# A change to a kernel

A Trainium2 kernel in raw Bass. Each change is traced through the code before it is run; then its result is given, and at the end why.

## The inputs

From the reference program:

~~~python
kernel_name = 'mk_sandwich_d2_jaxref_r8_f2f84b'
~~~

The reference program's inputs, by name, type and shape:

~~~text
L0_attn_x: float32 [4, 512, 256]
L0_attn_W_qkv: float32 [256, 768]
L0_attn_b_qkv: float32 [768]
L0_attn_W_out: float32 [256, 256]
L0_attn_b_out: float32 [256]
L0_ffn_Wr: float32 [32, 256]
L0_ffn_br: float32 [32]
L0_ffn_W1: float32 [32, 128, 256]
L0_ffn_W2: float32 [32, 256, 128]
L0_ffn_Ws1: float32 [256, 256]
L0_ffn_Ws2: float32 [256, 256]
L1_attn_W_attn: float32 [256, 768]
L1_attn_W_proj: float32 [256, 256]
L1_attn_lambda_q1: float32 [256]
L1_attn_lambda_k1: float32 [256]
L1_attn_lambda_q2: float32 [256]
L1_attn_lambda_k2: float32 [256]
L1_ffn_ln_w: float32 [256]
L1_ffn_ff_ln_w: float32 [256]
L1_ffn_wq: float32 [256, 2048]
L1_ffn_wk: float32 [256, 512]
L1_ffn_wv: float32 [256, 512]
L1_ffn_wo: float32 [2048, 256]
L1_ffn_gate_w: float32 [256, 8]
L1_ffn_w1: float32 [8, 256, 896]
L1_ffn_w3: float32 [8, 256, 896]
L1_ffn_w2: float32 [8, 896, 256]
~~~

## The kernel

This version passes the check below. Parts that the changes do not touch are left out, as marked.

~~~python
from contextlib import ExitStack
import concourse.bass as bass
from concourse import mybir
F32 = mybir.dt.float32
F32R = mybir.dt.float32r
BF16 = mybir.dt.bfloat16
U32 = mybir.dt.uint32
I32 = mybir.dt.int32
ALU = mybir.AluOpType
ACT = mybir.ActivationFunctionType
AX = mybir.AxisListType
P = 128
B, S, D = 4, 512, 256
KT = D // P
NQ = S // P
# ... lines 16 to 30 left out
class Core:
    def __init__(self, nc, ctx):
# ... lines 33 to 35 left out
        self.identb = self.sb("identb", [P, P], BF16)
        self.causal = self.sb("causal", [P, P], BF16)
        self.mhalf = self.sb("mhalf", [P, NQ], F32)
        self.bank = [ctx.enter_context(nc.psum_tensor(f"bank{i}", [P, 512], F32)) for i in range(8)]
    def sb(self, name, shape, dt):
        return self.ctx.enter_context(self.nc.sbuf_tensor(name, shape, dt))
# ... lines 42 to 50 left out
def hold(eng, spare):
    eng.sem_inc(spare, 1)
class Norm:
    def __init__(self, c, ctx, name):
        nc = c.nc
        def sb(n, shape):
            return ctx.enter_context(nc.sbuf_tensor(f"{name}_{n}", shape, F32))
# ... lines 58 to 91 left out
def load_constants(c, a, iota, before):
    nc = c.nc
    x_in, mask_in, cast = c.sem("x_in"), c.sem("mask_in"), c.sem("cast")
    with ExitStack() as ctx:
        mask = ctx.enter_context(nc.sbuf_tensor("mask", [P, P], F32))
        block = nc.Block()
        with block:
            @block.sync
            def _(sp):
                sp.dma_start(c.ident[:, :], a["ident"]).then_inc(mask_in, 16)
                sp.dma_start(mask[:, :], a["causal"]).then_inc(mask_in, 16)
# ... lines 103 to 107 left out
            def _(v):
                v.wait_ge(mask_in, 64)
                nc.vector.tensor_copy(c.identb[:, :], c.ident[:, :]).then_inc(cast, 1)
                nc.vector.tensor_copy(c.causal[:, :], mask[:, :]).then_inc(cast, 1)
# ... lines 112 to 114 left out
def narrow_projection(c, name, w_qk, w_v, b_qk, b_v, lambdas, q_parts, k_parts, vals):
    nc = c.nc
    with ExitStack() as ctx:
        def sb(n, shape, dt=F32):
            return ctx.enter_context(nc.sbuf_tensor(f"{name}_{n}", shape, dt))
# ... lines 120 to 136 left out
        tr, ps, pv = c.bank[0:2], c.bank[2:6], c.bank[6:8]
# ... lines 138 to 143 left out
        with block:
            @block.sync
            def _(sp):
                sp.sem_inc(parts_free, 1)
# ... lines 148 to 155 left out
                with sp.Fori(0, B) as b:
# ... lines 157 to 161 left out
                    sp.sem_inc(parts_free, 1)
# ... lines 163 to 223 left out
            @block.scalar
            def _(a):
                if lambdas is not None:
                    a.wait_ge(lam_sem, 2)
                    nc.scalar.activation(lam_ex[:, 2:4], lam_ex[:, 0:2], ACT.Exp).then_inc(lam_exp, 1)
                def keep_hT(b):
                    for k in range(KT):
                        a.wait_ge(tr_done, b * KT + k + 3)
                        if k == 0:
                            a.wait_ge(v_done, b * 2 + 2)
                        nc.scalar.copy(hT[:, k, :], tr[k][:, :]).then_inc(hT_ready, 1)
                def group(b, last):
                    for cc in range(4):
                        if cc == 0:
                            a.wait_ge(parts_free, b + 1)
                        a.wait_ge(xp_ready, b * 4 + cc + 5)
                        nc.scalar.copy(parts[:, cc, 0, :], xp[:, cc, :]).then_inc(hi_ready, 1)
                    if not last:
                        keep_hT(b + 1)
                    for cc in range(4):
                        a.wait_ge(r1_ready, b * 4 + cc + 1)
                        nc.scalar.copy(parts[:, cc, 1, :], r1[:, cc, :]).then_inc(mid_ready, 1)
                keep_hT(0)
                with a.Fori(0, B - 1) as b:
                    group(b, False)
                group(B - 1, True)
            @block.tensor
            def _(pe):
                def turn(b):
                    for k in range(KT):
                        for q in range(NQ):
                            if k == 0:
                                pe.wait_ge(h_ready, b * NQ + q + 1)
                            mm = nc.tensor.transpose(tr[k][:, q * P:(q + 1) * P], h[:, q, k * P:(k + 1) * P], c.ident[:, :])
                        mm.then_inc(tr_done, 1)
                def group(b, last):
                    pe.wait_ge(hT_ready, b * KT + KT)
                    for cc in range(4):
                        pe.wait_ge(xp_ready, b * 4 + cc + 1)
                        for k in range(KT):
                            mm = nc.tensor.matmul(ps[cc][:, :], wqk[:, k, cc * P:(cc + 1) * P], hT[:, k, :],
                                                  start=(k == 0), stop=(k == KT - 1))
                        mm.then_inc(qk_done, 1)
                    for q in range(NQ):
                        if q % 2 == 0:
                            pe.wait_ge(v_kept, b * 4 + q + 2)
                        for k in range(KT):
                            mm = nc.tensor.matmul(pv[q // 2][:, (q % 2) * D:(q % 2 + 1) * D], hT[:, k, q * P:(q + 1) * P],
                                                  wv[:, k, :], start=(k == 0), stop=(k == KT - 1))
                        if q % 2:
                            mm.then_inc(v_done, 1)
                    if not last:
                        turn(b + 1)
                pe.sem_inc(tr_done, KT)
                pe.sem_inc(v_done, 2)
                pe.sem_inc(xp_ready, 4)
                pe.sem_inc(v_kept, 4)
                pe.wait_ge(w_in, 16 * n_w)
                turn(0)
                with pe.Fori(0, B - 1) as b:
                    group(b, False)
                group(B - 1, True)
def grouped_attention(c, name, q_src, k_src, vals, out):
    nc = c.nc
    width = [(qt + 1) * P for qt in range(NQ)]
    STEPS = B * H
    PRODUCTS = [(0, 0), (0, 1), (1, 0)]
    with ExitStack() as ctx:
        def sb(n, shape, d=F32):
            return ctx.enter_context(nc.sbuf_tensor(f"{name}_{n}", shape, d))
        def sem(n):
            return c.sem(f"{name}_{n}")
        qs = [sb(f"q{s}", [P, 4, S]) for s in range(2)]
        ks = [sb(f"k{s}", [P, 1, S]) for s in range(2)]
        probs = [sb(f"probs{i}", [P, NQ, S]) for i in range(2)]
        pT = [[sb(f"pT{i}_{part}", [P, NQ, S], F32R) for part in ("high", "low")] for i in range(2)]
        vq = [[sb(f"v{i}_{part}", [P, NQ, GD], F32R) for part in ("high", "low")] for i in range(2)]
        nmax, rsum, rinv = sb("nmax", [P, 8, NQ]), sb("rsum", [P, 8, NQ]), sb("rinv", [P, 8, NQ])
        o_slot = [sb(f"o{i}", [P, S]) for i in range(2)]
        loaded = [sem("loaded0"), sem("loaded1")]
# ... lines 304 to 316 stand in the diff
            def _(sp):
                def load_quad(quad, s):
                    for dst, src in ((qs[s], q_src), (ks[s], k_src)):
                        sp.dma_start(dst[:, :, :], src[bass.ds(quad, 1), :, :, :].rearrange("a p u s -> p (a u) s")
                                     ).then_inc(loaded[s], 16)
                def store(n, j):
                    sp.wait_ge(o_ready, n + 3)
                    sp.dma_start(out[bass.ds(n, 1), :, :].rearrange("a p s -> p (a s)"), o_slot[j % 2][:, :]).then_inc(o_free[j % 2], 16)
                for s in range(2):
                    load_quad(s, s)
                    sp.sem_inc(o_free[s], 16)
                with sp.Fori(1, 8) as m:
                    for j in range(8):
                        store(8 * m + (j - 8), j)
                        if j in (2, 6):
                            s = j // 4
                            sp.wait_ge(scores_done, 32 * m + (16 * s - 16))
                            load_quad(2 * m + s, s)
                for j in range(8):
                    store(56 + j, j)
                for i in range(2):
                    sp.wait_ge(o_free[i], 16 * (STEPS // 2 + 1))
            @block.tensor
            def _(pe):
                def scores(m, j, qt):
# ... lines 342 to 353 stand in the diff
                    for i, (x, y) in enumerate(PRODUCTS):
                        mm = nc.tensor.matmul(obank[j % 2][:, kt * P:S], vq[s][x][:, kt, :], pT[j % 2][y][:, kt, kt * P:S],
                                              start=(kt == 0 and i == 0), stop=(kt == NQ - 1 and i == 2))
                    if kt == NQ - 1:
                        mm.then_inc(pv_done, 1)
                def step(m, j, following, before):
                    n = 8 * m + j
                    for qt in range(NQ):
                        if qt < NQ - 1:
                            pe.wait_ge(scaled, (NQ - 1) * n + qt + 1)
                        else:
# ... lines 365 to 371 stand in the diff
                            scores(*following, qt)
                        if before and qt:
# ... lines 374 to 380 stand in the diff
                for j in range(8):
                    step(0, j, back(0, j, -1), (0, j - 1) if j else None)
                with pe.Fori(1, 7) as m:
                    for j in range(8):
                        step(m, j, back(m, j, -1), back(m, j, 1))
                for j in range(8):
                    step(7, j, (7, j + 1) if j < 7 else None, back(7, j, 1))
                for kt in range(NQ):
                    values(7, 7, kt)
            @block.scalar
# ... lines 391 to 398 stand in the diff
                    hold(a, spare)
                    nc.scalar.copy(vq[s][0][:, :, :], vals[:, bass.ds(quad, 1), :, :].rearrange("p a k d -> p (a k) d")).then_inc(v_high, 1)
                def step(m, j, first, last):
                    n = 8 * m + j
                    for qt in range(NQ):
                        a.wait_ge(turned, NQ * n + qt + 1)
                        nc.scalar.copy(by_key(pT[j % 2][0], qt), turned_tile(qt)).then_inc(high_ready, 1)
                        if qt == 0:
                            a.wait_ge(rinv_ready, NQ * n + NQ)
                            tile = probs[j % 2][:, NQ - 1, :]
# ... lines 409 to 414 stand in the diff
                        high_values(2 * m + 2, 0, 8 * m + 4)
                high_values(0, 0, None)
                for qt in range(NQ):
                    exponentials(0, 0, qt)
                for j in range(8):
                    step(0, j, True, False)
                with a.Fori(1, 7) as m:
                    for j in range(8):
# ... lines 423 to 428 stand in the diff
                    for j in range(8):
                        for qt in range(NQ - 1):
                            g.wait_ge(rinv_ready, NQ * (8 * m + j) + qt + 1)
                            hold(g, spare)
                            tile = probs[j % 2][:, qt, 0:width[qt]]
                            g.tensor_scalar(tile, tile, rinv[:, j, qt:qt + 1], None, ALU.mult).then_inc(scaled, 1)
            @block.vector
# ... lines 436 to 442 stand in the diff
                    nc.vector.reciprocal(rinv[:, j, qt:qt + 1], rsum[:, j, qt:qt + 1]).then_inc(rinv_ready, 1)
                def low_values(quad, s):
# ... lines 445 to 454 stand in the diff
                            negated_max(*back(m, j, -1), qt)
                        v.wait_ge(high_ready, NQ * (8 * m + j) + qt + 1)
                        nc.vector.tensor_tensor(by_key(pT[j % 2][1], qt), turned_tile(qt), by_key(pT[j % 2][0], qt),
# ... lines 458 to 465 stand in the diff
                        low_values(2 * m + 2, 0)
                for qt in range(NQ):
                    negated_max(0, 0, qt)
                for qt in range(NQ):
                    reciprocal(0, 0, qt)
                low_values(0, 0)
                for j in range(8):
                    step(0, j, True, False)
                with v.Fori(1, 7) as m:
                    for j in range(8):
# ... lines 476 to 483 stand in the diff
    HEADS = B * H
    VW = 32
    def keys(qt):
        return (qt + 1) * P if causal else S
    def first_query(kt):
        return kt * P if causal else 0
    with ExitStack() as ctx:
        def sb(n, shape, d=F32):
            return ctx.enter_context(nc.sbuf_tensor(f"{name}_{n}", shape, d))
        def sem(n):
            return c.sem(f"{name}_{n}")
        qs = [sb(f"q{s}", [P, 4, S], BF16) for s in range(4)]
        ks = [sb(f"k{s}", [P, 4, S], BF16) for s in range(4)]
        probs = [sb(f"probs{i}", [P, NQ, S]) for i in range(2)]
        nmax = sb("nmax", [P, 8, NQ])
        rest = sb("rest", [P, 8, NQ])
        mparts = sb("mparts", [P, NQ, P], BF16)
        mT = [sb(f"mT{i}", [P, S], BF16) for i in range(2)]
        vq = [sb(f"vq{i}", [P, 4, NQ, VW]) for i in range(4)]
        pick_f = sb("pick_f", [P, 8])
        pick = sb("pick", [P, 8, P], BF16)
        oT = sb("oT", [P, S])
        rinv = sb("rinv", [P, NQ, 4])
        loaded = [sem(f"loaded{s}") for s in range(4)]
        rows_done, max_ready, split, max_turned, mT_ready = (
            sem(n) for n in ("rows", "max", "split", "max_turned", "mT"))
        cols_done, exp_done, pv_done, quad_done, oT_ready, o_turned, rinv_ready, o_ready, pick_ready = (
            sem(n) for n in ("cols", "exp", "pv", "quad", "oT", "o_turned", "rinv", "o", "pick"))
        spare, zeroed, held = sem("carry"), sem("zeroed"), sem("held")
        cbank, rbank, obank, mbank = c.bank[0:2], c.bank[2:4], c.bank[4:6], c.bank[6]
        def in_turn(b, h):
            return b + h // H, h % H
        block = nc.Block()
        with block:
            @block.sync
            def _(sp):
                def load_quad(quad, s):
                    for j in range(8):
                        for dst, src, part in ((qs[s], q_parts, Q_PART[j]), (ks[s], k_parts, K_PART[j])):
                            sp.dma_start(dst[16 * j:16 * (j + 1), :, :],
                                         src[part, bass.ds(quad, 1), :, :].rearrange("a (u d) s -> d (a u) s", d=HD)
                                         ).then_inc(loaded[s], 16)
                for s in range(4):
                    load_quad(s, s)
                with sp.Fori(1, B) as b:
                    for s in range(4):
                        sp.wait_ge(cols_done, b * (NQ * H) + (4 * NQ * (s + 1) - NQ * H))
                        load_quad(4 * b + s, s)
            @block.tensor
            def _(pe):
                def rows(b, h, qt):
                    s, u, w = h // 4, h % 4, keys(qt)
                    if u == 0 and qt == 0:
                        pe.wait_ge(loaded[s], (b + 1) * 256)
                    pe.wait_ge(max_ready, NQ * (H * b + h) + qt + 1)
                    mm = nc.tensor.matmul(rbank[qt % 2][:, 0:w], qs[s][:, u, qt * P:(qt + 1) * P], ks[s][:, u, 0:w],
                                          start=True, stop=not causal)
                    if causal:
                        mm = nc.tensor.matmul(rbank[qt % 2][:, w - P:w], c.identb[:, :], c.causal[:, :], start=False, stop=True)
                    mm.then_inc(rows_done, 1)
                def turn_maxima():
                    for qt in range(NQ):
                        mm = nc.tensor.matmul(mbank[:, qt * P:(qt + 1) * P], mparts[:, qt, :], c.identb[:, :],
                                              start=True, stop=True)
                    mm.then_inc(max_turned, 1)
                def cols(b, h, kt):
                    s, u, g, lo = h // 4, h % 4, h // 8, first_query(kt)
                    if h % 8 == 0 and kt == 0:
                        pe.wait_ge(mT_ready, 2 * b + g + 1)
                    dst = cbank[kt % 2]
                    nc.tensor.matmul(dst[:, lo:S], ks[s][:, u, kt * P:(kt + 1) * P], qs[s][:, u, lo:S], start=True, stop=False)
                    if causal:
                        nc.tensor.matmul(dst[:, lo:lo + P], c.causal[:, :], c.identb[:, :], start=False, stop=False)
                    nc.tensor.matmul(dst[:, lo:S], pick[:, h % 8, :], mT[g][:, lo:S], start=False, stop=True
                                     ).then_inc(cols_done, 1)
                def values(b, h, kt):
                    u, lo = h % 4, first_query(kt)
                    if u == 0 and kt == 0:
                        pe.wait_ge(held, 4 * b + h // 4 + 1)
                        pe.wait_ge(o_ready, 4 * b + h // 4 + 1)
                    mm = nc.tensor.matmul(obank[h // 4 % 2][VW * u:VW * (u + 1), lo:S], vq[h // 4][:, u, kt, :], probs[h % 2][:, kt, lo:S],
                                          start=(kt == 0), stop=(kt == NQ - 1))
                    if kt == NQ - 1:
                        mm.then_inc(pv_done, 1)
                def turn_quad(b, quad):
                    pe.wait_ge(oT_ready, 4 * b + quad + 1)
                    for qt in range(NQ):
                        mm = nc.tensor.transpose(obank[quad % 2][:, qt * P:(qt + 1) * P], oT[:, qt * P:(qt + 1) * P], c.ident[:, :])
                    mm.then_inc(o_turned, 1)
                def step(b, h, last):
                    for kt in range(NQ):
                        pe.wait_ge(exp_done, NQ * (H * b + h) + kt + 1)
                        if not (last and h == H - 1 and kt >= 2):
                            cols(*in_turn(b, h + (kt + 2) // NQ), (kt + 2) % NQ)
                        if not (last and h + LEAD >= H):
                            rows(*in_turn(b, h + LEAD), kt)
                        values(b, h, kt)
                        if h % 4 == 0 and h and kt == 1:
                            turn_quad(b, h // 4 - 1)
                        if h % 8 == 6 and kt == 3 and not (last and h == H - 2):
# ... lines 584 to 587 left out
                pe.sem_inc(max_ready, 2)
                pe.sem_inc(o_ready, 2)
                pe.sem_inc(max_turned, 1)
# ... lines 591 to 604 left out
            def _(a):
                def keep_maxima(b, g):
                    a.wait_ge(max_turned, 2 * b + g + 2)
                    nc.scalar.copy(mT[g][:, :], mbank[:, :]).then_inc(mT_ready, 1)
                def step(b, h, last):
                    for kt in range(NQ):
                        a.wait_ge(cols_done, NQ * (H * b + h) + kt + 1)
                        if kt == 0:
                            a.wait_ge(pv_done, H * b + h + 1)
                        lo = first_query(kt)
                        nc.scalar.activation(probs[h % 2][:, kt, lo:S], cbank[kt % 2][:, lo:S], ACT.Exp).then_inc(exp_done, 1)
                        if h % 8 == 7 and kt == 0 and not (last and h == H - 1):
                            keep_maxima(*((b, 1) if h < 8 else (b + 1, 0)))
                a.sem_inc(pv_done, 2)
# ... lines 619 to 625 left out
            def _(g):
# ... lines 627 to 632 left out
                def split_maxima(n):
# ... lines 634 to 636 left out
                    g.tensor_copy(part(0), nmax[:, :, :]).then_inc(split, 1)
                    g.wait_ge(split, n * 4 + 1)
                    g.tensor_tensor(rest[:, :, :], nmax[:, :, :], part(0), ALU.subtract).then_inc(split, 1)
# ... lines 640 to 644 left out
                def hold_values(b, quad):
                    g.wait_ge(pv_done, H * b + (1 if quad < 2 else 4))
# ... lines 647 to 654 left out
            def _(v):
                def maxima(b, h, qt, first=False):
                    if h % 8 == 0 and qt == 0 and not first:
                        v.wait_ge(split, 8 * b + 4 * (h // 8) - 2)
                    v.wait_ge(rows_done, NQ * (H * b + h) + qt + 1)
                    nc.vector.tensor_reduce(nmax[:, h % 8, qt:qt + 1], rbank[qt % 2][:, 0:keys(qt)], AX.X, ALU.max,
                                            negate=True).then_inc(max_ready, 1)
                def keep_quad(b, quad):
                    v.wait_ge(pv_done, H * b + 4 * quad + 6)
                    nc.vector.tensor_copy(oT[:, :], obank[quad % 2][:, :]).then_inc(oT_ready, 1)
                def divide_quad(b, quad):
                    v.wait_ge(o_turned, 4 * b + quad + 1)
                    o = obank[quad % 2][:, :].rearrange("p (q u w) -> p q u w", q=NQ, w=VW)
# ... lines 668 to 670 left out
                    nc.vector.tensor_tensor(dst,
                                            o[:, :, :, 0:HD], rinv[:, :, :].unsqueeze(3).to_broadcast([P, NQ, 4, HD]),
                                            ALU.mult).then_inc(o_ready, 1)
# ... lines 674 to 685 left out
                nc.vector.tensor_reduce(pick_f[:, :], c.ident[:, 0:24].rearrange("p (t j) -> p j t", t=3), AX.X,
# ... lines 687 to 697 left out
def narrow_output(c, name, attended, w_out, bias, factor):
    nc = c.nc
    with ExitStack() as ctx:
        def sb(n, shape):
            return ctx.enter_context(nc.sbuf_tensor(f"{name}_{n}", shape, F32))
# ... lines 703 to 708 left out
        w_in, o_ready, tr_done, oT_ready, y_done, y_ready, t_ready, x_ready, spare = (
            sem(n) for n in ("w_in", "o_ready", "tr_done", "oT_ready", "y_done", "y_ready", "t_ready", "x_ready", "spare"))
        tr, py = c.bank[0:2], c.bank[2:4]
        n_w = 1 + (bias is not None)
        block = nc.Block()
        with block:
# ... lines 715 to 720 left out
            def _(g):
                def keep_o(b):
                    g.wait_ge(tr_done, b * KT + KT)
                    hold(g, spare)
                    g.tensor_copy(o[:, :, :], attended[:, bass.ds(b * NQ, NQ), :]).then_inc(o_ready, 1)
# ... lines 726 to 731 left out
            def _(pe):
                def turn(b):
                    pe.wait_ge(o_ready, b + 1)
# ... lines 735 to 749 left out
                pe.sem_inc(tr_done, KT)
                pe.sem_inc(y_done, 2)
                pe.sem_inc(y_ready, 2)
# ... lines 753 to 790 left out
def router_input(c, name, src, rms, col_scale, w_router, bias, n_experts, hT_all, h_all, logits,
                 h_slots=None):
    nc = c.nc
    with ExitStack() as ctx:
        def sb(n, shape):
            return ctx.enter_context(nc.sbuf_tensor(f"{name}_{n}", shape, F32))
# ... lines 797 to 808 left out
        tr, pl = c.bank[0:2], c.bank[2]
        n_w = 1 + (bias is not None) + (col_scale is not None)
        block = nc.Block()
        with block:
# ... lines 813 to 848 left out
            def _(g):
                g.sem_inc(kept, kept_per)
# ... lines 851 to 861 left out
            def _(a):
                with a.Fori(0, B) as b:
                    for k in range(KT):
# ... lines 865 to 868 left out
                        if col_scale is None:
                            nc.scalar.copy(hT[:, k, :], tr[k][:, :]).then_inc(hT_ready, 1)
# ... lines 871 to 873 left out
            def _(pe):
                pe.sem_inc(tr_done, KT)
                pe.sem_inc(lg_done, 1)
# ... lines 877 to 897 left out
def sigmoid_gates(c, name, logits, iota, gates):
    nc = c.nc
    KG, EG = 4, E0 // G0
    with ExitStack() as ctx:
        def sb(n, shape, dt=F32):
            return ctx.enter_context(nc.sbuf_tensor(f"{name}_{n}", shape, dt))
# ... lines 904 to 912 left out
        with block:
            @block.scalar
            def _(a):
                nc.scalar.activation(ex[:, :, :], logits[:, :, :], ACT.Exp, scale=-1.0).then_inc(ex_ready, 1)
            @block.vector
            def _(v):
                nv = nc.vector
                link = Chain(v, step).link
                def top8(scores):
                    for t in range(NT):
                        ins = nv.max(top[:, t, :], scores[:, t, :])
                    link(ins)
                    for t in range(NT):
                        ins = nv.max_index(idx[:, t, :], top[:, t, :], scores[:, t, :])
                    link(ins)
                    link(nv.tensor_copy(idxf[:, :, :], idx[:, :, :]))
                def among(out, n, k):
# ... lines 930 to 932 left out
                    link(nv.tensor_reduce(out, e, AX.X, ALU.add))
# ... lines 934 to 937 left out
                for i, (x, y, op) in enumerate(((0, 1, ALU.max), (0, 1, ALU.min), (2, 3, ALU.max), (2, 3, ALU.min))):
# ... lines 939 to 952 left out
                link(nv.tensor_reduce(den[:, 0, :], sel[:, :, :], AX.X, ALU.add))
# ... lines 954 to 957 left out
def relu2_experts(c, name, hT, gates, w, acc):
# ... lines 959 to 962 left out
    with ExitStack() as ctx:
        def sb(n, shape, dt=F32):
            return ctx.enter_context(nc.sbuf_tensor(f"{name}_{n}", shape, dt))
# ... lines 966 to 975 left out
        ph, py = c.bank[0:4], c.bank[4:8]
# ... lines 977 to 979 left out
        with block:
# ... lines 981 to 993 left out
            def _(pe):
# ... lines 995 to 1005 left out
                def down(p, u, s):
# ... lines 1007 to 1009 left out
                    for q in range(NQ):
                        for n, (x, y) in enumerate(PRODUCTS):
# ... lines 1012 to 1028 left out
            def _(a):
                def split_weights(p, s, count, first=False):
                    a.wait_ge(loaded[s], 16 * count)
                    if not first:
                        a.wait_ge(y_done, 8 * p - 7)
                    nc.scalar.copy(wp[s][0][:, :, :], ws[s][:, :, :]).then_inc(w_high, 1)
                def unit(p, u):
# ... lines 1036 to 1038 left out
                    nc.scalar.copy(ap[0][:, u % 4, :], act[:, u % 4, :]).then_inc(act_high, 1)
                split_weights(0, 0, 1, True)
                for g in range(B):
                    for k in range(KT):
                        nc.scalar.copy(hp[0][:, k, g * S:(g + 1) * S], hT[:, k, g * S:(g + 1) * S]).then_inc(h_high, 1)
# ... lines 1044 to 1069 left out
            def _(v):
# ... lines 1071 to 1087 left out
                v.sem_inc(acc_done, 2 * NQ)
# ... lines 1089 to 1131 left out
def grouped_projection(c, name, a, z, vals, q_dram, k_dram):
# ... lines 1133 to 1135 left out
    with ExitStack() as ctx:
        def sb(n, shape):
            return ctx.enter_context(nc.sbuf_tensor(f"{name}_{n}", shape, F32))
# ... lines 1139 to 1149 left out
        tr, ps, pv = c.bank[0:2], c.bank[2:6], c.bank[6:8]
        block = nc.Block()
        with block:
            @block.sync
            def _(sp):
                sp.sem_inc(rot_free, 1)
# ... lines 1156 to 1158 left out
                with sp.Fori(0, B) as b:
# ... lines 1160 to 1167 left out
                    sp.sem_inc(rot_free, 1)
# ... lines 1169 to 1190 left out
            def _(g):
                g.sem_inc(rot_ready, 2)
# ... lines 1193 to 1201 left out
            def _(s):
                s.wait_ge(w_in, 64)
                with s.Fori(0, B) as b:
# ... lines 1205 to 1208 left out
                    for q in range(NQ):
                        s.wait_ge(v_done, b * NQ + (q + 1))
                        hold(s, spare)
                        nc.scalar.copy(vals[:, bass.ds(b * KVH, KVH), q, :],
                                       pv[q % 2][:, :].rearrange("p (g d) -> p g d", d=GD)).then_inc(v_kept, 1)
            @block.tensor
            def _(pe):
                pe.sem_inc(tr_done, KT)
                pe.sem_inc(qk_done, NC)
# ... lines 1218 to 1240 left out
def grouped_output(c, name, o_dram, w_out, z):
    nc = c.nc
    with ExitStack() as ctx:
        def sb(n, shape):
            return ctx.enter_context(nc.sbuf_tensor(f"{name}_{n}", shape, F32))
# ... lines 1246 to 1251 left out
        py = c.bank[0:4]
        block = nc.Block()
        with block:
# ... lines 1255 to 1267 left out
            def _(pe):
                pe.sem_inc(z_ready, NQ)
# ... lines 1270 to 1286 left out
def two_highest(c, name, logits, iota, eq, pair):
    nc = c.nc
    K = 2
    with ExitStack() as ctx:
        def sb(n, shape, dt=F32):
            return ctx.enter_context(nc.sbuf_tensor(f"{name}_{n}", shape, dt))
# ... lines 1293 to 1296 left out
        with block:
            @block.scalar
            def _(a):
                a.wait_ge(diff_ready, 1)
                nc.scalar.activation(ex[:, :], diff[:, :], ACT.Exp).then_inc(ex_ready, 1)
# ... lines 1302 to 1319 left out
def routed_slots(c, name, eq, before, iota, pos, block_expert):
    nc = c.nc
    with ExitStack() as ctx:
        def sb(n, shape, dt=F32):
            return ctx.enter_context(nc.sbuf_tensor(f"{name}_{n}", shape, dt))
# ... lines 1325 to 1332 left out
        rank, tile_total = c.bank[0], c.bank[1]
        block = nc.Block()
        with block:
# ... lines 1336 to 1346 left out
            def _(v):
                nv = nc.vector
                link = Chain(v, step).link
                nv.tensor_reduce(chosen[:, :, :], eq[:, :, :, :], AX.X, ALU.add).then_inc(chosen_ready, 1)
# ... lines 1351 to 1354 left out
                for i, d in enumerate((1, 2, 4, 8)):
# ... lines 1356 to 1362 left out
                link(nv.tensor_reduce(nb[:, :], above[:, :, :], AX.X, ALU.add))
                blocks = nb
                for i, d in enumerate((1, 2, 4)):
# ... lines 1366 to 1369 left out
                first = off[1]
                link(nv.tensor_tensor(first[:, :], blocks[:, :], nb[:, :], ALU.subtract))
# ... lines 1372 to 1374 left out
                link(nv.tensor_scalar(off[0][:, :], first[:, :], float(SLOTS), None, ALU.mult))
                link(nv.tensor_tensor(base[:, :, :], base[:, :, :], off[0][:, :].unsqueeze(1).to_broadcast([P, NT, E1]), ALU.add))
                for k in range(2):
                    link(nv.tensor_tensor(prod[:, :, :], base[:, :, :], eq[:, :, :, k], ALU.mult))
                    link(nv.tensor_reduce(posf[:, k, :], prod[:, :, :], AX.X, ALU.add))
                    link(nv.tensor_copy(pos[k][:, :], posf[:, k, :]))
                link(nv.tensor_tensor(cmp[:, :, :], first[:, :].unsqueeze(1).to_broadcast([P, BLOCKS, E1]),
                                      iota[:, 0:BLOCKS].unsqueeze(2).to_broadcast([P, BLOCKS, E1]), ALU.is_le))
                link(nv.tensor_reduce(eb[:, :], cmp[:, :, :], AX.X, ALU.add))
# ... lines 1384 to 1397 left out
def swiglu_blocks(c, name, h_slots, y_slots, w, col_scale, block_expert):
# ... lines 1399 to 1403 left out
    with ExitStack() as ctx:
        def sb(n, shape):
            return ctx.enter_context(nc.sbuf_tensor(f"{name}_{n}", shape, F32))
# ... lines 1407 to 1417 left out
        ph, py, tr = c.bank[0:4], c.bank[4:6], c.bank[6]
        block = nc.Block()
        with block:
            @block.sync
            def _(sp):
# ... lines 1423 to 1429 left out
                for s in range(2):
                    sp.sem_inc(y_free[s], 16)
# ... lines 1432 to 1511 left out
def combine(c, name, y_slots, pos, pair, z):
    nc = c.nc
    with ExitStack() as ctx:
        def sb(n, shape):
            return ctx.enter_context(nc.sbuf_tensor(f"{name}_{n}", shape, F32))
# ... lines 1517 to 1548 left out
def build(nc, a, out):
    with ExitStack() as ctx:
        c = Core(nc, ctx)
        iota = c.sb("iota", [P, E0], F32)
        before = c.sb("before", [P, P], F32)
# ... lines 1554 to 1556 left out
        with ExitStack() as stage:
# ... lines 1558 to 1560 left out
            narrow_attention(c, "a_att", q_parts, k_parts, vals, attended, causal=True)
            narrow_output(c, "a_out", attended, a["a_wout"], a["a_bout"], 1.0)
        c.end_stage()
        with ExitStack() as stage:
            def sb(n, shape):
                return stage.enter_context(nc.sbuf_tensor(n, shape, F32))
# ... lines 1567 to 1572 left out
        with ExitStack() as stage:
# ... lines 1574 to 1577 left out
            narrow_attention(c, "c_att", q_parts, k_parts, vals, attended, causal=False)
# ... lines 1579 to 1590 left out
        with ExitStack() as stage:
            def sb(n, shape):
                return stage.enter_context(nc.sbuf_tensor(n, shape, F32))
# ... lines 1594 to 1614 left out
def laid_out(i):
# ... lines 1616 to 1636 left out
    return {
# ... lines 1638 to 1643 left out
        "causal": np.where(r[None, :] <= r[:, None], 0.0, -1e38).astype(np.float32),
# ... lines 1645 to 1669 left out
~~~

## The check

Each version is built for the chip and then run in the instruction-level simulator with its race detector on. The run must end, and the outputs must be finite and agree with the reference within bounds. A version can fail by a data race, a semaphore race, a deadlock, NaN or inf, wrong values, a read of memory that it has not written, or a refusal by the build. The simulator fills memory that was never written with NaN and refuses most reads of bytes that still belong to an earlier tile.

## Change 1, to the kernel above

~~~diff
--- before.py
+++ after.py
@@ -304,13 +304,15 @@
         o_free = [sem("o_free0"), sem("o_free1")]
         scores_done, max_ready, exp_done, scaled, turned, high_ready, low_ready, v_high, v_low, pv_done, o_ready, rinv_ready, last_scaled, spare = (
             sem(n) for n in ("scores", "max", "exp", "scaled", "turned", "high", "low", "v_high", "v_low", "pv", "o", "rinv", "last_scaled", "carry"))
-        sbank, tbank, obank = c.bank[0:4], c.bank[4:6], c.bank[6:8]
+        place = [(0, 0), (1, 0), (0, P), (2, 0)]
+        stile, ttile = ([c.bank[3 * i + k][:, lo:lo + width[qt]] for qt, (k, lo) in enumerate(place)] for i in range(2))
+        obank = c.bank[6:8]
         def back(m, j, d):
             return m + (j - d) // 8, (j - d) % 8
         def by_key(t, qt):
             return t[:, 0:qt + 1, qt * P:(qt + 1) * P]
         def turned_tile(qt):
-            return tbank[qt % 2][:, 0:width[qt]].rearrange("p (k q) -> p k q", q=P)
+            return ttile[qt].rearrange("p (k q) -> p k q", q=P)
         block = nc.Block()
         with block:
             @block.sync
@@ -342,12 +344,12 @@
                     s, u, w = j // 4, j % 4, width[qt]
                     if u == 0 and qt == 0:
                         pe.wait_ge(loaded[s], (m + 1) * 32)
-                    nc.tensor.matmul(sbank[qt][:, 0:w], qs[s][:, u, qt * P:(qt + 1) * P], ks[s][:, 0, 0:w], start=True, stop=False)
-                    nc.tensor.matmul(sbank[qt][:, w - P:w], c.identb[:, :], c.causal[:, :], start=False, stop=True).then_inc(scores_done, 1)
+                    nc.tensor.matmul(stile[qt], qs[s][:, u, qt * P:(qt + 1) * P], ks[s][:, 0, 0:w], start=True, stop=False)
+                    nc.tensor.matmul(stile[qt][:, w - P:w], c.identb[:, :], c.causal[:, :], start=False, stop=True).then_inc(scores_done, 1)
                 def values(m, j, kt):
                     n, s = 8 * m + j, j // 4
                     if kt == 0:
-                        pe.wait_ge(low_ready, NQ * n + NQ + 2)
+                        pe.wait_ge(low_ready, NQ * n + NQ + 4)
                         pe.wait_ge(o_ready, n + 1)
                         if j % 4 == 0:
                             pe.wait_ge(v_low, 2 * m + s + 1)
@@ -365,7 +367,7 @@
                             pe.wait_ge(last_scaled, n + 1)
                         pe.wait_ge(low_ready, NQ * n + qt + 1)
                         for kt in range(qt + 1):
-                            mm = nc.tensor.transpose(tbank[qt % 2][:, kt * P:(kt + 1) * P],
+                            mm = nc.tensor.transpose(ttile[qt][:, kt * P:(kt + 1) * P],
                                                      probs[j % 2][:, qt, kt * P:(kt + 1) * P], c.ident[:, :])
                         mm.then_inc(turned, 1)
                         if following:
@@ -374,7 +376,7 @@
                             values(*before, qt - 1)
                     if before:
                         values(*before, NQ - 1)
-                pe.sem_inc(low_ready, 2)
+                pe.sem_inc(low_ready, NQ)
                 pe.sem_inc(o_ready, 2)
                 for qt in range(NQ):
                     scores(0, 0, qt)
@@ -391,8 +393,12 @@
             def _(a):
                 def exponentials(m, j, qt):
                     a.wait_ge(max_ready, NQ * (8 * m + j) + qt + 1)
-                    nc.scalar.activation(probs[j % 2][:, qt, 0:width[qt]], sbank[qt][:, 0:width[qt]], ACT.Exp,
+                    nc.scalar.activation(probs[j % 2][:, qt, 0:width[qt]], stile[qt], ACT.Exp,
                                          bias=nmax[:, j, qt:qt + 1], accum_out=rsum[:, j, qt:qt + 1]).then_inc(exp_done, 1)
+                def keep(m, j):
+                    a.wait_ge(pv_done, 8 * m + j + 1)
+                    a.wait_ge(o_free[j % 2], 16 * (4 * m + j // 2 + 1))
+                    nc.scalar.copy(o_slot[j % 2][:, :], obank[j % 2][:, :]).then_inc(o_ready, 1)
                 def high_values(quad, s, used):
                     if used is not None:
                         a.wait_ge(pv_done, used)
@@ -409,6 +415,8 @@
                             nc.scalar.activation(tile, tile, ACT.Copy, scale=rinv[:, j, NQ - 1:NQ]).then_inc(last_scaled, 1)
                         if not (last and j == 7):
                             exponentials(*back(m, j, -1), qt)
+                        if qt == 0 and not (first and j < 2):
+                            keep(*back(m, j, 2))
                     if j == 1:
                         high_values(2 * m + 1, 1, None if first else 8 * m)
                     if j == 5 and not last:
@@ -423,6 +431,8 @@
                         step(m, j, False, False)
                 for j in range(8):
                     step(7, j, False, True)
+                keep(7, 6)
+                keep(7, 7)
             @block.gpsimd
             def _(g):
                 with g.Fori(0, STEPS // 8) as m:
@@ -436,7 +446,7 @@
             def _(v):
                 def negated_max(m, j, qt):
                     v.wait_ge(scores_done, NQ * (8 * m + j) + qt + 1)
-                    nc.vector.tensor_reduce(nmax[:, j, qt:qt + 1], sbank[qt][:, 0:width[qt]], AX.X, ALU.max,
+                    nc.vector.tensor_reduce(nmax[:, j, qt:qt + 1], stile[qt], AX.X, ALU.max,
                                             negate=True).then_inc(max_ready, 1)
                 def reciprocal(m, j, qt):
                     v.wait_ge(exp_done, NQ * (8 * m + j) + qt + 1)
@@ -445,10 +455,6 @@
                     v.wait_ge(v_high, quad + 1)
                     nc.vector.tensor_tensor(vq[s][1][:, :, :], vals[:, bass.ds(quad, 1), :, :].rearrange("p a k d -> p (a k) d"),
                                             vq[s][0][:, :, :], ALU.subtract).then_inc(v_low, 1)
-                def keep(m, j):
-                    v.wait_ge(pv_done, 8 * m + j + 1)
-                    v.wait_ge(o_free[j % 2], 16 * (4 * m + j // 2 + 1))
-                    nc.vector.tensor_copy(o_slot[j % 2][:, :], obank[j % 2][:, :]).then_inc(o_ready, 1)
                 def step(m, j, first, last):
                     for qt in range(NQ):
                         if not (last and j == 7):
@@ -458,8 +464,6 @@
                                                 ALU.subtract).then_inc(low_ready, 1)
                         if not (last and j == 7):
                             reciprocal(*back(m, j, -1), qt)
-                        if qt == 0 and not (first and j < 2):
-                            keep(*back(m, j, 2))
                     if j == 1:
                         low_values(2 * m + 1, 1)
                     if j == 5 and not last:
@@ -476,8 +480,6 @@
                         step(m, j, False, False)
                 for j in range(8):
                     step(7, j, False, True)
-                keep(7, 6)
-                keep(7, 7)
 def narrow_attention(c, name, q_parts, k_parts, vals, out, causal):
     nc = c.nc
     LEAD = 10
~~~

### Trace

1. The hunks in order.
- Hunk 1: `sbank`/`tbank` become `stile`/`ttile` through `place`; `turned_tile` takes `ttile[qt]`. Banks 0 to 5, `obank` stays banks 6 and 7.
- Hunk 2: `scores` writes `stile[qt]`; `values` waits `low_ready` at `NQ * n + NQ + 4`.
- Hunk 3: transposes write `ttile[qt]`.
- Hunk 4: the starting `low_ready` increment goes from 2 to `NQ`.
- Hunk 5: `exponentials` reads `stile[qt]`; `keep` becomes a ScalarE copy.
- Hunks 6 and 7: ScalarE calls `keep` at `qt == 0` and twice at the end.
- Hunk 8: `negated_max` reads `stile[qt]`.
- Hunks 9 to 11: VectorE loses `keep` and its calls.

2. Layout. `width` is 128, 256, 384, 512. For i = 0, qt 0 is bank 0 columns 0:128, qt 1 is bank 1 columns 0:256, qt 2 is bank 0 columns 128:512, and qt 3 is all of bank 2. For i = 1 the same holds in banks 3, 4, 3, 5. 128 + 384 = 512 fp32, so no tile leaves its bank, and no bytes are shared. `i` is bound as the outer generator yields each list, so the two lists differ as intended. The slices `stile[qt][:, w - P:w]` stay inside each tile. What is new is that qt 0 and qt 2 share a bank, in the scores and in the turned tiles; before, the four scores had four banks.

3. Do the start flags damage a group? PE runs `scores(…, 0)` as a whole two-matmul group before `scores(…, 2)`. The start=True of qt 2 clears the written bits of bank 0, but the qt 0 group is already complete and its data stay. In the next step qt 0 clears the bits after the qt 2 group is complete. No group is left open across a clear, so the sums are right.

4. Is a turned tile overwritten too early? PE waits `low_ready, NQ * n + qt + 1`, with 4 given at the start, so 4n + qt - 3 real lows are needed: low (n-1, qt) must be done. For n = 0 this asks nothing; for n = 1, qt = 2 it asks 3 lows, which are (0, 0) to (0, 2). The low follows `high_ready` of the same tile, so both readers of the same bytes are finished. For `values(n-1, 0)` the wait is 4(n-1) + 8 = 4n + 4, less 4 gives 4n lows: all of step n-1. At the end, `values(7, 7, 0)` has 4·63 + 8 = 260 = 4 + 256. The counts are consistent.

5. Is `keep` on ScalarE sound? In step n it runs after high (n, 0), which waited `turned` 4n + 1. PE issued `values(n-2, 3)` at the end of step n-1, before that transpose, so `pv_done` n-1 is reached. `values(n-1, 0)` in step n waits `o_ready` at n; two are given, so n-2 keeps are needed, and the last of them, keep(n-3), runs in ScalarE's step n-1. For n = 2 none is needed; for n = 3 keep(0), made in step 2. The last, `values(7, 7, 0)`, wants 64, that is 62 keeps, and keep(61) is in step 63. No cycle. The copy reads PSUM and writes fp32 SBUF, which is legal, and stores still count `n + 3`. The two final keeps move with their waits on `pv_done` and `o_free`.

6. Are probabilities and `pT` still protected with the looser lag? `exponentials(n+1, qt)` writes `probs[(n+1) % 2]` after `max_ready`, after `scores_done`, which PE issues after all of step n-1's transposes. High (n, qt) writes `pT[n % 2]` after `turned` of step n, which comes after `values(n-2, 3)`. The Trainium skill states that matmuls complete in program order. Both close.

7. Does anything order the two tiles of bank 0? Prologue: PE runs `for qt in range(NQ): scores(0, 0, qt)`; inside `scores` the only wait is on `loaded`, at qt = 0. After `scores(0, 0, 0)` increments `scores_done` to 1, VectorE may pass `v.wait_ge(scores_done, ...)` at 1 and read bank 0 columns 0:128 over all partitions; ScalarE follows at `max_ready` 1. PE meanwhile issues qt 1 and then qt 2, whose matmul writes bank 0 columns 128:512. No wait stands between that write and either read. Likewise VectorE's maximum of (0, 0, 2) and ScalarE's exponential of (0, 0, 0) read bank 0 with nothing between them.

8. Do the loop's waits order it later? PE step n at qt 2 waits `scaled` at 3n + 3, which follows reciprocal (n, 2), and low (n-1, 2). Both belong to work before or beside step n's own turned tiles. It then transposes qt 2 into bank 3 columns 128:512. High (n, 0) and low (n, 0) read bank 3 columns 0:128; they start at `turned` 4n + 1, which PE gave two turns earlier, and PE waits for neither. For n = 1: PE needs `low_ready` 7, three lows, all of step 0, while high (1, 0) is index 4. Then `scores(n+1, 2)` writes bank 0 while the maximum or exponential of (n+1, 0) may be reading it. `values(n-1, 0)` between them waits only for step n-1's lows and an old keep. In the previous code the lag of two lows made transpose (n, 2) wait for low (n, 0); raising the starting count to 4 removed exactly that order.

9. Does separation by columns excuse it? The Trainium skill's PSUM page says that two engines on one bank and 32-partition quadrant at once raise a collision even with disjoint columns, and asks that PSUM be guarded by bank and quadrant, not by address. Every access here covers all 128 partitions, so all four quadrants coincide. The two tiles are separate bytes, but the bank is not guarded, and the suspicion stands.

10. Remaining places. `obank` is written by PE and read by ScalarE alone, under `pv_done` and `o_ready`. qt 1 and qt 3 have banks of their own. Nothing else is found.

11. Weighing. Values, counts and progress hold, so no wrong numbers or hang are forecast. The unordered use of banks 0 and 3 by TensorE against VectorE and ScalarE is present from the prologue and in every step, on every schedule as missing order. The forecast is a PSUM bank conflict reported as a data race. The remaining chance of a pass rests on a checker that compares only bytes, or on timing that keeps the accesses apart.

Verdict before the run: it fails with a data race (chance of passing: 17 in 100).

### Result

The version failed with a data race.

~~~text
PsumBankConflict: PSUM bank conflict (core 0): DVE READ(bank0) and the earlier PE WRITE(bank0) both use PSUM bank 0, partitions 0-31, and nothing orders them: the earlier instruction is PE instruction #5814 and engine DVE is only synchronized with PE instructions through #5810.
Prior Instruction I-10069 :  PE Matmult out=[dt.float32@bank0_set+384:[[512, 128], [1, 128]]] in=[dt.bfloat16@causal_set:[[128, 128], [1, 128]], dt.bfloat16@identb_set:[[128, 128], [1, 128]]] start_tensor_calc=False stop_tensor_calc=True tile_size=(128, 128) tile_position=(0, 0)  update:S[d_att_scores]++1
Current Instruction I-12093 : DVE TensorReduce wait:S[d_att_scores]>=1 out=[dt.float32@d_att_nmax_set:[[32, 128], [1, 1]]] in=[dt.float32@bank0_set:[[512, 128], [1, 128]]] op=AluOpType.max axis=AxisListType.X negate=True  update:S[d_att_max]++1
~~~

## Trying a fix

Steps 7 to 9 found it: PE #5814 is the second matmul of `scores(0, 0, 2)` (bank0+384), the DVE reduce needs only `S[d_att_scores]>=1`, synchronized through #5810. PE must wait for both readers of the bank's other tile, in scores and turned tiles alike.

~~~diff
--- before.py
+++ after.py
@@ -345,4 +345,6 @@
                     if u == 0 and qt == 0:
                         pe.wait_ge(loaded[s], (m + 1) * 32)
+                    if qt == 2:
+                        pe.wait_ge(exp_done, NQ * (8 * m + j) + 1)
                     nc.tensor.matmul(stile[qt], qs[s][:, u, qt * P:(qt + 1) * P], ks[s][:, 0, 0:w], start=True, stop=False)
                     nc.tensor.matmul(stile[qt][:, w - P:w], c.identb[:, :], c.causal[:, :], start=False, stop=True).then_inc(scores_done, 1)
@@ -366,5 +368,7 @@
                         else:
                             pe.wait_ge(last_scaled, n + 1)
-                        pe.wait_ge(low_ready, NQ * n + qt + 1)
+                        pe.wait_ge(low_ready, NQ * n + qt + (1 if qt % 2 else 3))
+                        if qt == 0:
+                            pe.wait_ge(exp_done, NQ * n + 3)
                         for kt in range(qt + 1):
                             mm = nc.tensor.transpose(ttile[qt][:, kt * P:(kt + 1) * P],
~~~

Exponential (n, 0) follows its maximum, so `exp_done` closes both readers before `scores(n, 2)`; `NQ * n + 3` closes qt 2 before the next qt 0. The even `low_ready` waits, less 4 given, demand 4n - 1 and 4n + 1 lows, which guards bank 3. Every awaited instruction needs only earlier PE work, so no cycle shows. The risk is an overlooked cross-engine pair or a hidden second fault. Chance of passing: 88 in 100.

The patched version passed the check.

The run confirms that the two added `exp_done` waits, which guard bank 0, and the raised even `low_ready` counts, which guard bank 3, are enough together; it tested none of them alone, and nothing was run on a chip. The patch cures the fault and keeps the packed tiles and the ScalarE `keep`. For the even turned tiles it asks again for the lows that the kernel before change 1 asked for, 4n - 1 and 4n + 1; only the odd ones, which now have banks of their own, keep the lag of four. One wait is wider than needed: `pe.wait_ge(exp_done, NQ * n + 3)` also holds transpose (n, 0), though only `scores(n + 1, 0)` needs it, and in the last step no scores follow.

## Why change 1 failed

The deciding rule is the guard by bank × quadrant in the Trainium skill's PSUM page; disjoint columns give no leave. Before the change each score tile had a bank of its own, and the `low_ready` lag of two protected the shared turned banks. By the PSUM page a chip would be harmed whenever the accesses overlap in time: an error and, for the readers, mostly wrong data (not run).

The trace in hindsight. The forecast was right. Step 7 decided it: its prologue pair, the write of tile 2 against the maximum of tile 0, is the pair in the message.

Step 2 is wrong that sharing a bank is new for the turned tiles: the old `tbank[qt % 2]` already put qt 0 and qt 2 in one bank. Only the scores' sharing is new; for the turned tiles the change removed the order.

Step 8 has one false phrase: `values(n-1, 0)` "waits only for step n-1's lows and an old keep". When its `j % 4` is 0 it also waits `v_low`, which gives no bank order here, so the finding stands.

Steps 3 and 4 tested clears and bytes, not the reverse bank pairs: the next tile 0 against the previous tile 2's exponential or low. The patched version orders those too.

The result settles step 11's doubt: the checker compares banks, not only bytes.

To carry over. When a change packs tiles into one PSUM bank, find a wait, or a chain of waits, that orders each engine's access to one tile against every other engine's access to its bank neighbour in the same 32-partition quadrant, in both directions, even where columns do not overlap.
